# A change to a kernel

A Trainium2 kernel in raw Bass. Each change is traced through the code before it is run; then its result is given, and at the end why.

## The inputs

The reference program's inputs, by name, type and shape:

~~~text
L0_attn_a_x_in: float32 [8, 512, 128]
L0_attn_a_W_in: float32 [128, 256]
L0_attn_a_W_x: float32 [128, 160]
L0_attn_a_W_dt: float32 [128, 128]
L0_attn_a_b_dt: float32 [128]
L0_attn_a_A_log: float32 [128, 16]
L0_attn_a_D_param: float32 [128]
L0_attn_a_W_out: float32 [128, 128]
L0_attn_a_ln_g: float32 [128]
L0_attn_a_ln_b: float32 [128]
L0_attn_b_Wq: float32 [128, 128]
L0_attn_b_Wk: float32 [128, 128]
L0_attn_b_Wv: float32 [128, 128]
L0_attn_b_Wo: float32 [128, 128]
L0_attn_b_bo: float32 [128]
L0_ffn_w_gate: float32 [352, 128]
L0_ffn_w_up: float32 [352, 128]
L0_ffn_w_down: float32 [128, 352]
L1_attn_a_Wq: float32 [128, 1024]
L1_attn_a_Wk: float32 [128, 1024]
L1_attn_a_Wv: float32 [128, 1024]
L1_attn_a_Wo: float32 [1024, 128]
L1_attn_a_Wf: float32 [128, 16]
L1_attn_a_bf: float32 [16]
L1_attn_a_Wg: float32 [128, 1024]
L1_attn_a_qnw: float32 [1024]
L1_attn_a_knw: float32 [1024]
L1_attn_a_onw: float32 [64]
L1_attn_a_kconv_w: float32 [1024, 4]
L1_attn_a_vconv_w: float32 [1024, 4]
L1_attn_b_qkv_w: float32 [384, 128]
L1_attn_b_qkv_b: float32 [384]
L1_attn_b_out_w: float32 [128, 128]
L1_attn_b_out_b: float32 [128]
L1_ffn_weight: float32 [128, 128]
~~~

## The kernel

This version passes the check below. Parts that the changes do not touch are left out, as marked.

~~~python
from collections import namedtuple
from contextlib import ExitStack
import concourse.bass as bass
from concourse import mybir
F32 = mybir.dt.float32
BF16 = mybir.dt.bfloat16
I32 = mybir.dt.int32
ALU = mybir.AluOpType
ACT = mybir.ActivationFunctionType
AX_X = mybir.AxisListType.X
P = 128
D = 128
B = 8
T = 512
NT = T // P
N_STATE = 16
FF = 352
FQ = 16
FB = FF // FQ
# ... lines 20 to 22 left out
GA = HEADS_A // 2
TAPS = 4
HEADS_B = 16
# ... lines 26 to 30 left out
def wait_apart(engine, w, sem, value):
    engine.wait_ge(sem, value)
    engine.sem_inc(w.passed, 1)
def named(**items):
    return namedtuple("Named", items)(*items.values())
class Stage:
# ... lines 37 to 39 left out
        self.used = []
# ... lines 41 to 48 left out
    def sb(self, name, shape, dt=F32):
        return self.stack.enter_context(self.nc.sbuf_tensor(f"{self.name}_{name}", shape, dt))
    def ps(self, name, shape, dt=F32):
        return self.stack.enter_context(self.nc.psum_tensor(f"{self.name}_ps_{name}", shape, dt))
    def sems(self, names):
        found = {n: self.nc.alloc_semaphore(f"{self.name}_{n}") for n in names.split()}
        self.used += found.values()
        return named(**found)
    def block(self):
        return self.nc.Block(no_gpsimd_drain=True)
def layernorm_stage(nc, name, w, src, dst, residual=None):
    with Stage(nc, name) as st:
# ... lines 61 to 66 left out
        step = [st.sb(f"step{h}", [P, T]) for h in range(2)]
# ... lines 68 to 138 left out
def prepare_weights(nc, w):
    with Stage(nc, "prep") as st:
# ... lines 141 to 143 left out
        scale = st.sb("scale", [P, nblk])
# ... lines 145 to 150 left out
        bias_ps = st.ps("bias", [P, 1])
        tr = [st.ps(f"tr{k}", [P, 512]) for k in range(3)]
        s = st.sems("zero load step quant prod copied tr trc act")
        with st.block() as block:
# ... lines 155 to 165 left out
            def _(dve):
                n = 0
                def step(ins):
                    nonlocal n
                    n += 1
                    ins.then_inc(s.step, 1)
                    dve.wait_ge(s.step, n)
# ... lines 173 to 223 left out
def ssm_stages(nc, w, X, XN):
    with Stage(nc, "ssm") as outer:
# ... lines 226 to 230 left out
        with Stage(nc, "ssmf") as st:
            xps, zps, rps, dps, bps = (st.ps(n, [P, T]) for n in ("xps", "zps", "rps", "dps", "bps"))
# ... lines 233 to 331 left out
        with Stage(nc, "scan") as st:
# ... lines 333 to 335 left out
            cps = st.ps("c", [P, 2, T])
# ... lines 337 to 412 left out
        with Stage(nc, "ssmo") as st:
            ops = st.ps("out", [P, T])
# ... lines 415 to 438 left out
def ffn0_stages(nc, w, X, XN):
# ... lines 440 to 442 left out
    with Stage(nc, "ffn") as outer:
        XQ = outer.sb("xq", [P, B, T])
        with Stage(nc, "fx") as st:
            NB = NT * XB
            xc = [st.sb(f"xc{k}", [P, T]) for k in range(2)]
            tps = [st.ps(f"t{k}", [P, NB, FQ]) for k in range(2)]
            qps = [st.ps(f"q{k}", [P, T]) for k in range(2)]
            amax, scale, inv = ([st.sb(f"{n}{k}", [P, NB]) for k in range(2)] for n in ("amax", "scale", "inv"))
# ... lines 451 to 510 left out
        with Stage(nc, "fh") as st:
            xc = st.sb("xc", [P, T])
            gps = [st.ps(f"g{k}", [P, FF]) for k in range(2)]
# ... lines 514 to 517 left out
            amax, scale, inv = ([st.sb(f"{n}{k}", [P, FB]) for k in range(2)] for n in ("amax", "scale", "inv"))
# ... lines 519 to 604 left out
def linear_attention_stage(nc, w, X, XN):
    with Stage(nc, "la") as st:
        xc = st.sb("xc", [P, T])
        uT = st.sb("uT", [P, T])
        V = st.sb("v", [P, NT, P + 1])
# ... lines 610 to 618 left out
        with st.block() as block:
            def turn(pe, i, t):
                pe.wait_ge(s.yt, NT * i + t + 1)
                pe.wait_ge(s.x, i)
                pe.transpose(tps[:, t * P:(t + 1) * P], YT[t % 2][:, :], w.ident[:, :]).then_inc(s.t, 1)
            @block.tensor
            def _(pe):
                with pe.Fori(0, B) as i:
# ... lines 627 to 636 left out
                    for t in range(NT):
# ... lines 638 to 640 left out
                        for k in range(NT):
                            lhs = AT[k][:, (t - k) * P:(t - k + 1) * P] if k <= t else w.neg[:, :]
                            m = pe.matmul(yps[t % 2][:, :], lhs, V[:, k, :], start=(k == 0), stop=(k == NT - 1))
                        m.then_inc(s.y, 1)
                        if t:
                            turn(pe, i, t - 1)
                    turn(pe, i, NT - 1)
            @block.scalar
            def _(act):
                act.wait_ge(s.ones, 1)
                with act.Fori(0, B) as i:
                    act.wait_ge(s.a, NT * i)
                    act.wait_ge(s.v, i)
                    act.activation(xc[:, :], XN[:, i, :], ACT.Copy).then_inc(s.xc, 1)
                    act.wait_ge(s.u, i + 1)
                    act.activation(uT[:, :], ups[:, :], ACT.Copy).then_inc(s.uc, 1)
                    act.wait_ge(s.v, i + 1)
                    act.wait_ge(s.y, NT * i)
                    act.activation(V[:, :, 0:P], vps[:, :, :], ACT.Copy).then_inc(s.vc, 1)
                    for k in range(NT):
                        act.wait_ge(s.a, NT * i + k + 1)
                        act.wait_ge(s.mask, NT * i)
                        act.activation(AT[k][:, :], aps[k % 2][:, 0:T - k * P], ACT.Copy).then_inc(s.ac, 1)
            @block.gpsimd
            def _(pool):
                pool.memset(V[:, :, P:P + 1], 1.0).then_inc(s.ones, 1)
# ... lines 667 to 672 left out
            def _(dve):
                with dve.Fori(0, B) as i:
                    for t in range(NT):
                        n, k = NT * i + t, t % 2
                        dve.wait_ge(s.y, n + 1)
                        dve.tensor_scalar(rs[:, t:t + 1], yps[k][:, P:P + 1], 1e-5, None, ALU.add).then_inc(s.rs, 1)
# ... lines 679 to 684 left out
                    dve.scalar_tensor_tensor(X[:, i, :], tps[:, :], w.vecs[:, 2:3], X[:, i, :], ALU.add, ALU.add).then_inc(s.x, 1)
def ffn1_stage(nc, w, X, XN):
    with Stage(nc, "sf") as st:
        yps = [st.ps(f"y{k}", [P, T]) for k in range(2)]
        s = st.sems("y x")
        with st.block() as block:
            @block.tensor
            def _(pe):
                with pe.Fori(0, B // 2) as i:
                    for h in range(2):
                        pe.wait_ge(s.x, 2 * i)
                        pe.matmul(yps[h][:, :], w.signT[:, :], XN[:, 2 * i + h, :], start=True, stop=True).then_inc(s.y, 1)
            @block.vector
            def _(dve):
                with dve.Fori(0, B // 2) as i:
                    for h in range(2):
                        dve.wait_ge(s.y, 2 * i + h + 1)
                        dve.tensor_tensor(X[:, 2 * i + h, :], X[:, 2 * i + h, :], yps[h][:, :], ALU.add).then_inc(s.x, 1)
def forgetting_attention_stages(nc, w, X, XN):
    EXT = TAPS - 1
    with Stage(nc, "fa") as outer:
        NCUM3 = outer.sb("ncum3", [96, B, T], BF16)
        NCT = outer.sb("ncT", [P, B, NT, HEADS_A])
        with Stage(nc, "fg") as st:
# ... lines 709 to 712 left out
            ones = st.sb("ones", [96, T])
            s = st.sems("ones f ab e ln mn ng cum hi r1 mid r2 put t tc")
            with st.block() as block:
                @block.tensor
                def _(pe):
                    with pe.Fori(0, B) as i:
                        pe.wait_ge(s.mn, i)
                        pe.wait_ge(s.ab, i)
                        pe.matmul(fps[:, :], w.wf[:, :], XN[:, i, :], start=True, stop=True).then_inc(s.f, 1)
                        pe.wait_ge(s.cum, i + 1)
                        wait_apart(pe, w, s.tc, i)
                        for t in range(NT):
                            m = pe.transpose(tps[:, t, :], cum[0:HEADS_A, t * P:(t + 1) * P], w.ident[0:HEADS_A, 0:HEADS_A])
                        m.then_inc(s.t, 1)
                @block.scalar
                def _(act):
                    act.preload_act_table_set("natural_log_exp_and_others")
                    with act.Fori(0, B) as i:
                        act.wait_ge(s.f, i + 1)
                        act.wait_ge(s.e, i)
                        act.activation(ab[:, :], fps[:, :], ACT.Abs, bias=w.vecs[0:96, 3:4]).then_inc(s.ab, 1)
                        act.wait_ge(s.ab, i + 1)
                        act.wait_ge(s.ln, i)
                        act.activation(e[:, :], ab[:, :], ACT.Exp, scale=-1.0).then_inc(s.e, 1)
                        act.wait_ge(s.e, i + 1)
                        act.wait_ge(s.ng, i)
                        act.activation(ln[:, :], e[:, :], ACT.Ln, bias=w.one[0:96, 0:1]).then_inc(s.ln, 1)
                        act.wait_ge(s.t, i + 1)
                        act.activation(NCT[:, i, :, :], tps[:, :, :], ACT.Copy).then_inc(s.tc, 1)
                @block.vector
                def _(dve):
                    dve.memset(ones[:, :], 1.0).then_inc(s.ones, 1)
                    dve.wait_ge(s.ones, 1)
                    with dve.Fori(0, B) as i:
                        dve.wait_ge(s.ab, i + 1)
                        dve.wait_ge(s.ng, i)
                        dve.tensor_scalar(mn[:, :], fps[:, :], w.vecs[0:96, 3:4], 0.0, ALU.add, ALU.min).then_inc(s.mn, 1)
# ... lines 750 to 752 left out
                        dve.tensor_tensor(ng[:, :], ln[:, :], mn[:, :], ALU.subtract).then_inc(s.ng, 1)
# ... lines 754 to 756 left out
                        dve.tensor_tensor_scan(cum[:, :], ones[:, :], ng[:, :], 0.0, ALU.mult, ALU.add).then_inc(s.cum, 1)
                        dve.wait_ge(s.cum, i + 1)
                        dve.tensor_copy(NCUM3[:, i, :], cum[:, :]).then_inc(s.hi, 1)
                        dve.wait_ge(s.hi, i + 1)
                        dve.wait_ge(s.r2, i)
                        dve.tensor_tensor(r1[:, :], cum[:, :], NCUM3[:, i, :], ALU.subtract).then_inc(s.r1, 1)
                        dve.wait_ge(s.r1, i + 1)
                        dve.wait_ge(s.put, 2 * i)
                        dve.tensor_copy(mid[:, :], r1[:, :]).then_inc(s.mid, 1)
                        dve.wait_ge(s.mid, i + 1)
                        dve.tensor_tensor(r2[:, :], r1[:, :], mid[:, :], ALU.subtract).then_inc(s.r2, 1)
                        dve.tensor_copy(NCUM3[32:64, i, :], mid[32:64, :]).then_inc(s.put, 1)
                        dve.wait_ge(s.r2, i + 1)
                        dve.tensor_copy(NCUM3[64:96, i, :], r2[64:96, :]).then_inc(s.put, 1)
        Q, K, V, G = (outer.sb(n, [P, B, T]) for n in "QKVG")
        wp = outer.sb("wp", [P, 4, P])
        vec = outer.sb("vec", [P, 3 + 2 * TAPS])
        wo = outer.sb("wo", [P, P])
        selh = outer.sb("selh", [96, 2, P], BF16)
        qw = outer.sb("qw", [P, 1])
        with nc.Fori(0, GA) as g:
# ... lines 778 to 783 stand in the diff
        cps = [st.ps(f"c{k}", [P, T]) for k in range(2)]
        pad = [st.sb(f"pad{k}", [P, EXT + T]) for k in range(2)]
        acc = [[st.sb(f"a{j}{k}", [P, T]) for k in range(2)] for j in range(TAPS)]
        vs = st.sb("vs", [P, T])
        s = st.sems("w zero qw q g qc gout k kc a0 a1 a2 a3 silu vt out")
        with st.block() as block:
            @block.sync
            def _(sp):
                sp.dma_start(wp[:, :, :], w.wp_dram[g]).then_inc(s.w, 16)
                sp.dma_start(vec[:, :], w.vecg_dram[g]).then_inc(s.w, 16)
                sp.dma_start(wo[:, :], w.woa_dram[g]).then_inc(s.w, 16)
                sp.dma_start(selh[:, :, :], w.selh_dram[g]).then_inc(s.w, 16)
                sp.wait_ge(s.w, 64)
# ... lines 797 to 834 stand in the diff
                    pool.memset(pad[k][:, 0:EXT], 0.0).then_inc(s.zero, 1)
                pool.wait_ge(s.w, 64)
                pool.tensor_scalar(qw[:, :], vec[:, 0:1], DH_A ** -0.5, None, ALU.mult).then_inc(s.qw, 1)
                pool.wait_ge(s.qw, 1)
# ... lines 839 to 855 stand in the diff
        ms = [st.ps(f"ms{k}", [P, 2, T]) for k in range(2)]
        ln = [st.sb(f"ln{k}", [P, 2, T]) for k in range(2)]
        rr = [st.sb(f"rr{k}", [P, 2, T]) for k in range(2)]
        s = st.sems("sq ms ln r norm")
        with st.block() as block:
            @block.gpsimd
            def _(pool):
                with pool.Fori(0, B // 2) as i:
                    for h in range(2):
                        wait_apart(pool, w, s.ms, 2 * i)
                        for j, src in enumerate((Q, K)):
                            pool.tensor_tensor(sq[h][:, j, :], src[:, 2 * i + h, :], src[:, 2 * i + h, :], ALU.mult).then_inc(s.sq, 1)
                pool.wait_ge(s.sq, 2 * B)
            @block.tensor
# ... lines 870 to 879 left out
            def _(act):
                act.preload_act_table_set("natural_log_exp_and_others")
                with act.Fori(0, B // 2) as i:
                    for h in range(2):
# ... lines 884 to 886 left out
                        act.activation(ln[h][:, :, :], ms[h][:, :, :], ACT.Ln, bias=w.eps_rms[:, 0:1]).then_inc(s.ln, 1)
                    for h in range(2):
                        n = 2 * i + h
                        act.wait_ge(s.ln, n + 1)
                        act.wait_ge(s.norm, 4 * i)
                        act.activation(rr[h][:, :, :], ln[h][:, :, :], ACT.Exp, scale=-0.5).then_inc(s.r, 1)
            @block.vector
            def _(dve):
                with dve.Fori(0, B // 2) as i:
                    for h in range(2):
                        n = 2 * i + h
                        dve.wait_ge(s.r, n + 1)
                        for j, (src, wt) in enumerate(((Q, qw[:, 0:1]), (K, vec[:, 1:2]))):
                            x = src[:, 2 * i + h, :]
                            dve.scalar_tensor_tensor(x, x, wt, rr[h][:, j, :], ALU.mult, ALU.mult).then_inc(s.norm, 1)
def forget_attend(nc, w, X, Q, K, V, G, vec, wo, selh, NCUM3, NCT, g):
# ... lines 903 to 908 stand in the diff
        mhl = st.sb("mhl", [P, U, 2], BF16)
# ... lines 910 to 930 stand in the diff
                        if h == 0:
                            pe.wait_ge(s.lno, n)
                        pe.matmul(msps[64 * h:64 * h + 64, :], w.ones_out[:, h, :], osq[h][:, :], start=True, stop=True).then_inc(s.mso, 1)
                def project(n):
# ... lines 935 to 988 stand in the diff
                    act.wait_ge(s.mso, 2 * n + 2)
# ... lines 990 to 1069 stand in the diff
    with Stage(nc, "ra") as outer:
        parts = [[outer.sb(f"{n}{k}", [P, B, T], BF16) for k in range(3)] for n in "qk"]
        V = outer.sb("v", [P, B, T])
        with Stage(nc, "rp") as st:
            xc = st.sb("xc", [P, T])
            pps = [st.ps(f"p{k}", [P, T]) for k in range(4)]
            vps = st.ps("v", [P, T])
            ssps = st.ps("ss", [P, 2, T])
            ra, rb, rot, sq, cl, ln, r, un, d1, d2 = (st.sb(n, [P, 2, T]) for n in ("ra", "rb", "rot", "sq", "cl", "ln", "r", "un", "d1", "d2"))
            s = st.sems("xc p v vc ra rb rot sq ss cl ln r un hi d1 mid lo put")
            with st.block() as block:
                @block.sync
                def _(sp):
                    with sp.Fori(0, B) as i:
                        for part, done in enumerate((s.hi, s.mid, s.lo)):
# ... lines 1085 to 1089 left out
                def _(pe):
                    with pe.Fori(0, B) as i:
                        for k in range(4):
                            pe.wait_ge(s.ra, 2 * i)
                            pe.wait_ge(s.rb, 2 * i)
                            pe.matmul(pps[k][:, :], w.qk1[:, k, :], XN[:, i, :], start=True, stop=True).then_inc(s.p, 1)
# ... lines 1096 to 1106 left out
                def _(dve):
                    with dve.Fori(0, B) as i:
                        for j in range(2):
                            dve.wait_ge(s.p, 4 * i + 2 * j + 2)
                            dve.wait_ge(s.rot, i)
                            dve.scalar_tensor_tensor(ra[:, j, :], pps[2 * j][:, :], w.bqk[:, 2 * j:2 * j + 1], w.cos[:, :], ALU.add, ALU.mult).then_inc(s.ra, 1)
                            dve.scalar_tensor_tensor(rb[:, j, :], pps[2 * j + 1][:, :], w.bqk[:, 2 * j + 1:2 * j + 2], w.sin[:, :], ALU.add, ALU.mult).then_inc(s.rb, 1)
# ... lines 1114 to 1120 left out
                def _(act):
                    act.preload_act_table_set("natural_log_exp_and_others")
                    with act.Fori(0, B) as i:
                        act.wait_ge(s.v, i)
                        act.activation(xc[:, :], XN[:, i, :], ACT.Copy).then_inc(s.xc, 1)
                        act.wait_ge(s.rot, i + 1)
                        act.wait_ge(s.ss, i)
                        act.activation(sq[:, :, :], rot[:, :, :], ACT.Square).then_inc(s.sq, 1)
                        act.wait_ge(s.v, i + 1)
                        act.activation(V[:, i, :], vps[:, :], ACT.Copy).then_inc(s.vc, 1)
                        act.wait_ge(s.cl, i + 1)
                        act.wait_ge(s.r, i)
                        act.activation(ln[:, :, :], cl[:, :, :], ACT.Ln, scale=2.0 ** 30).then_inc(s.ln, 1)
                        act.wait_ge(s.ln, i + 1)
                        act.wait_ge(s.un, i)
                        act.activation(r[:, :, :], ln[:, :, :], ACT.Exp, scale=-0.5, bias=w.half30[:, 0:1]).then_inc(s.r, 1)
                @block.gpsimd
                def _(pool):
                    with pool.Fori(0, B) as i:
# ... lines 1140 to 1142 left out
                        pool.tensor_tensor(rot[:, :, :], ra[:, :, :], rb[:, :, :], ALU.add).then_inc(s.rot, 1)
                        wait_apart(pool, w, s.un, i + 1)
                        for j in range(2):
                            pool.tensor_copy(parts[j][0][:, i, :], un[:, j, :]).then_inc(s.hi, 1)
                        pool.wait_ge(s.hi, 2 * i + 2)
                        wait_apart(pool, w, s.lo, 2 * i)
                        for j in range(2):
                            m = pool.tensor_tensor(d1[:, j, :], un[:, j, :], parts[j][0][:, i, :], ALU.subtract)
# ... lines 1151 to 1155 left out
                        for j in range(2):
                            pool.tensor_tensor(parts[j][2][:, i, :], d1[:, j, :], parts[j][1][:, i, :], ALU.subtract).then_inc(s.lo, 1)
                    pool.wait_ge(s.lo, 2 * B)
        with Stage(nc, "rt") as st:
            GROUPS = HEADS_B // 4
            HALF = NT // 2
            order = ((0, 0), (0, 1), (1, 0), (1, 1), (0, 2), (2, 0))
            stack = [[st.sb(f"{n}{k}", [ROWS, HEADS_B, T], BF16) for k in range(1)] for n in "qk"]
            va = st.sb("va", [P, NT, HEADS_B, 32])
            pr = [[st.sb(f"p{h}{j}", [P, HALF, T]) for j in range(4)] for h in range(2)]
# ... lines 1166 to 1169 left out
            sps = [st.ps(f"s{k}", [P, HALF, T]) for k in range(2)]
            ops = [st.ps(f"o{k}", [P, T]) for k in range(2)]
            tps = st.ps("t", [P, NT, 4, 32])
            fps = st.ps("f", [P, T])
            s = st.sems("ones stack va sc exp pv osb t ri ot t2 otc f x")
            U = 2 * HEADS_B
            with st.block() as block:
                @block.sync
                def _(sp):
                    with sp.Fori(0, B) as i:
                        sp.wait_ge(s.sc, U * i)
                        for r, (kp, qp) in enumerate(order):
# ... lines 1182 to 1186 left out
                def _(pool):
                    pool.memset(va[:, :, :, :], 1.0).then_inc(s.ones, 1)
                    pool.wait_ge(s.ones, 1)
                    with pool.Fori(0, B) as i:
                        wait_apart(pool, w, s.pv, GROUPS * 2 * i)
                        for t in range(NT):
                            src = V[:, i, t * P:(t + 1) * P].rearrange("p (h c) -> p h c", c=DH_B)
                            pool.tensor_copy(va[:, t, :, 0:DH_B], src).then_inc(s.va, 1)
                    pool.wait_ge(s.va, NT * B)
                @block.tensor
                def _(pe):
                    with pe.Fori(0, B) as i:
                        def values(step):
                            q4, half = divmod(step, 2)
                            pe.wait_ge(s.exp, U * i + 4 * step + 4)
                            if half == 0:
                                pe.wait_ge(s.osb, GROUPS * i + max(q4 - 1, 0))
                            for t in range(HALF):
                                for j in range(4):
                                    m = pe.matmul(ops[q4 % 2][32 * j:32 * j + 32, :], va[:, HALF * half + t, 4 * q4 + j, :], pr[half][j][:, t, :],
                                                  start=(half == 0 and t == 0), stop=(half == 1 and t == HALF - 1))
                            m.then_inc(s.pv, 1)
                        def turn(q4):
                            pe.wait_ge(s.osb, GROUPS * i + q4 + 1)
                            pe.wait_ge(s.ot, GROUPS * i + q4)
                            for t in range(NT):
                                m = pe.transpose(tps[:, t, :, :].rearrange("p a b -> p (a b)"), osb[:, t * P:(t + 1) * P], w.ident[:, :])
                            m.then_inc(s.t, 1)
                        pe.wait_ge(s.stack, 16 * 2 * len(order) * (i + 1))
                        pe.wait_ge(s.va, NT * (i + 1))
                        for step in range(2 * GROUPS):
                            q4, half = divmod(step, 2)
                            for j in range(4):
                                u = 4 * step + j
                                pe.wait_ge(s.exp, U * i + max(u - 1, 0))
                                hd = 4 * q4 + j
                                for t in range(HALF):
                                    a = (HALF * half + t) * P
                                    m = pe.matmul(sps[u % 2][:, t, :], stack[1][0][:, hd, a:a + P], stack[0][0][:, hd, :], start=True, stop=True)
# ... lines 1226 to 1242 left out
                def _(act):
                    with act.Fori(0, B) as i:
                        for u in range(U):
                            step, j = divmod(u, 4)
# ... lines 1247 to 1268 left out
def hybrid_kernel(nc, d, out, stop=99):
    Stage.opened.clear()
    with Stage(nc, "w") as st:
        X = st.sb("X", [P, B, T])
        XN = st.sb("XN", [P, B, T])
# ... lines 1274 to 1283 left out
            tile(name, BF16 if name in ("selm", "mask_ts", "mask_st", "identb") else F32)
# ... lines 1285 to 1289 left out
        sems = st.sems("loaded passed")
# ... lines 1291 to 1323 left out
        lo, hi = stop if isinstance(stop, tuple) else (0, stop)
# ... lines 1325 to 1327 left out
def constants():
# ... lines 1329 to 1347 left out
    selh = np.zeros((GA, 96, 2, P), np.float32)
# ... lines 1349 to 1352 left out
    selm = np.zeros((4 * NT, 2 * NT, P), np.float32)
# ... lines 1354 to 1406 left out
~~~

## The check

Each version is built for the chip and then run in the instruction-level simulator with its race detector on. The run must end, and the outputs must be finite and agree with the reference within bounds. A version can fail by a data race, a semaphore race, a deadlock, NaN or inf, wrong values, a read of memory that it has not written, or a refusal by the build. The simulator fills memory that was never written with NaN and refuses most reads of bytes that still belong to an earlier tile.

## Change 1, to the kernel above

~~~diff
--- before.py
+++ after.py
@@ -778,6 +778,11 @@
             forget_project(nc, w, XN, Q, K, V, G, wp, vec, wo, selh, qw, g, EXT)
             forget_rms(nc, w, Q, K, V, vec, qw, g)
             forget_attend(nc, w, X, Q, K, V, G, vec, wo, selh, NCUM3, NCT, g)
+def pipeline(engine, step):
+    step(0, None)
+    with engine.Fori(1, B) as i:
+        step(i, i - 1)
+    step(None, B - 1)
 def forget_project(nc, w, XN, Q, K, V, G, wp, vec, wo, selh, qw, g, EXT):
     with Stage(nc, "fp") as st:
         qps, gps, vt = st.ps("q", [P, T]), st.ps("g", [P, T]), st.ps("vt", [P, T])
@@ -797,38 +802,44 @@
             @block.tensor
             def _(pe):
                 pe.wait_ge(s.w, 64)
-                with pe.Fori(0, B) as i:
+                def step(n, last):
                     for k in range(2):
-                        pe.wait_ge(s.kc, 2 * i + k)
-                        pe.matmul(cps[k][:, :], wp[:, 1 + k, :], XN[:, i, :], start=True, stop=True).then_inc(s.k, 1)
-                    pe.wait_ge(s.qc, i)
-                    pe.matmul(qps[:, :], wp[:, 0, :], XN[:, i, :], start=True, stop=True).then_inc(s.q, 1)
-                    pe.wait_ge(s.gout, i)
-                    pe.matmul(gps[:, :], wp[:, 3, :], XN[:, i, :], start=True, stop=True).then_inc(s.g, 1)
-                    pe.wait_ge(s.silu, 2 * i + 2)
-                    pe.wait_ge(s.out, i)
-                    for t in range(NT):
-                        m = pe.transpose(vt[:, t * P:(t + 1) * P], vs[:, t * P:(t + 1) * P], w.ident[:, :])
-                    m.then_inc(s.vt, 1)
+                        if n is not None:
+                            pe.wait_ge(s.kc, 2 * n + k)
+                            pe.matmul(cps[k][:, :], wp[:, 1 + k, :], XN[:, n, :], start=True, stop=True).then_inc(s.k, 1)
+                    if n is not None:
+                        pe.wait_ge(s.qc, n)
+                        pe.matmul(qps[:, :], wp[:, 0, :], XN[:, n, :], start=True, stop=True).then_inc(s.q, 1)
+                        pe.wait_ge(s.gout, n)
+                        pe.matmul(gps[:, :], wp[:, 3, :], XN[:, n, :], start=True, stop=True).then_inc(s.g, 1)
+                    if last is not None:
+                        pe.wait_ge(s.silu, 2 * last + 2)
+                        pe.wait_ge(s.out, last)
+                        for t in range(NT):
+                            m = pe.transpose(vt[:, t * P:(t + 1) * P], vs[:, t * P:(t + 1) * P], w.ident[:, :])
+                        m.then_inc(s.vt, 1)
+                pipeline(pe, step)
             @block.scalar
             def _(act):
                 act.wait_ge(s.zero, 2)
-                with act.Fori(0, B) as i:
+                def step(n, last):
                     for k in range(2):
-                        act.wait_ge(s.k, 2 * i + k + 1)
-                        act.wait_ge(s.a3, 2 * i + k)
-                        act.activation(pad[k][:, EXT:EXT + T], cps[k][:, :], ACT.Copy).then_inc(s.kc, 1)
-                        act.wait_ge(s.kc, 2 * i + k + 1)
-                        act.wait_ge(s.a1, 2 * i + k)
-                        act.activation(acc[0][k][:, :], pad[k][:, 0:T], ACT.Copy, scale=vec[:, 3 + TAPS * k:4 + TAPS * k]).then_inc(s.a0, 1)
-                    act.wait_ge(s.q, i + 1)
-                    act.activation(Q[:, i, :], qps[:, :], ACT.Copy).then_inc(s.qc, 1)
-                    act.wait_ge(s.g, i + 1)
-                    act.activation(G[:, i, :], gps[:, :], ACT.Silu).then_inc(s.gout, 1)
-                    for k in range(2):
-                        act.wait_ge(s.a3, 2 * i + k + 1)
-                        act.wait_ge(s.vt, i)
-                        act.activation(vs[:, :] if k else K[:, i, :], acc[3][k][:, :], ACT.Silu).then_inc(s.silu, 1)
+                        if n is not None:
+                            act.wait_ge(s.k, 2 * n + k + 1)
+                            act.wait_ge(s.a3, 2 * n + k)
+                            act.activation(pad[k][:, EXT:EXT + T], cps[k][:, :], ACT.Copy).then_inc(s.kc, 1)
+                            act.wait_ge(s.kc, 2 * n + k + 1)
+                            act.activation(acc[0][k][:, :], pad[k][:, 0:T], ACT.Copy, scale=vec[:, 3 + TAPS * k:4 + TAPS * k]).then_inc(s.a0, 1)
+                        if last is not None:
+                            act.wait_ge(s.a3, 2 * last + k + 1)
+                            act.wait_ge(s.vt, last)
+                            act.activation(vs[:, :] if k else K[:, last, :], acc[3][k][:, :], ACT.Silu).then_inc(s.silu, 1)
+                    if n is not None:
+                        act.wait_ge(s.q, n + 1)
+                        act.activation(Q[:, n, :], qps[:, :], ACT.Copy).then_inc(s.qc, 1)
+                        act.wait_ge(s.g, n + 1)
+                        act.activation(G[:, n, :], gps[:, :], ACT.Silu).then_inc(s.gout, 1)
+                pipeline(act, step)
             @block.gpsimd
             def _(pool):
                 for k in range(2):
@@ -839,17 +850,19 @@
             @block.vector
             def _(dve):
                 dve.wait_ge(s.w, 64)
-                with dve.Fori(0, B) as i:
-                    for k in range(2):
-                        n = 2 * i + k
-                        for j, (before, after) in enumerate(((s.a0, s.a1), (s.a1, s.a2), (s.a2, s.a3)), 1):
-                            tap = 3 + TAPS * k + j
-                            dve.wait_ge(before, n + 1)
-                            if j == 3:
-                                dve.wait_ge(s.silu, n)
-                            dve.scalar_tensor_tensor(acc[j][k][:, :], pad[k][:, j:j + T], vec[:, tap:tap + 1], acc[j - 1][k][:, :], ALU.mult, ALU.add).then_inc(after, 1)
-                    dve.wait_ge(s.vt, i + 1)
-                    dve.tensor_copy(V[:, i, :], vt[:, :]).then_inc(s.out, 1)
+                def step(n, last):
+                    if n is not None:
+                        for k in range(2):
+                            for j, (before, after) in enumerate(((s.a0, s.a1), (s.a1, s.a2), (s.a2, s.a3)), 1):
+                                tap = 3 + TAPS * k + j
+                                dve.wait_ge(before, 2 * n + k + 1)
+                                if j == 3:
+                                    dve.wait_ge(s.silu, 2 * n + k)
+                                dve.scalar_tensor_tensor(acc[j][k][:, :], pad[k][:, j:j + T], vec[:, tap:tap + 1], acc[j - 1][k][:, :], ALU.mult, ALU.add).then_inc(after, 1)
+                    if last is not None:
+                        dve.wait_ge(s.vt, last + 1)
+                        dve.tensor_copy(V[:, last, :], vt[:, :]).then_inc(s.out, 1)
+                pipeline(dve, step)
 def forget_rms(nc, w, Q, K, V, vec, qw, g):
     with Stage(nc, "fr") as st:
         sq = [st.sb(f"sq{k}", [P, 2, T]) for k in range(2)]
@@ -903,6 +916,7 @@
     U = 2 * NT
     with Stage(nc, "ft") as st:
         qn, kn = st.sb("qn", [P, T]), st.sb("kn", [P, T])
+        qm, km = st.sb("qm", [P, T], BF16), st.sb("km", [P, T], BF16)
         va = st.sb("va", [P, NT, 2, P])
         nc2 = st.sb("nc2", [P, NT, 2])
         nm = st.sb("nm", [P, U])
@@ -910,21 +924,57 @@
         mrow = st.sb("mrow", [2 * U, P], BF16)
         pr = [[st.sb(f"p{h}{t}", [P, T - t * P]) for t in range(NT)] for h in range(2)]
         osq = [st.sb(f"osq{h}", [P, T]) for h in range(2)]
-        lno, ro, on, og = (st.sb(n, [P, T]) for n in ("lno", "ro", "on", "og"))
+        ob, lno, ro, on, og = (st.sb(n, [P, T]) for n in ("ob", "lno", "ro", "on", "og"))
         mps = [st.ps(f"m{k}", [P, T]) for k in range(2)]
         rps = mps[1]
         sps = [st.ps(f"s{k}", [P, T]) for k in range(2)]
         ops = [st.ps(f"o{h}", [P, T]) for h in range(2)]
         msps, wps = st.ps("ms", [P, T]), st.ps("w", [P, T])
-        s = st.sems("ones load va ncs sm mx hi ml rt rc sc exp pv osq mso lno ro on og wo x")
-        def first(e, body):
-            body(e, 0, None)
-            with e.Fori(1, B) as i:
-                body(e, i, i - 1)
-            body(e, None, B - 1)
+        s = st.sems("ones load mload va ncs sm mx hi ml rt rc sc exp pv osq ob mso lno ro on og wo x")
+        def over(engine, step):
+            step(0, 1, None)
+            with engine.Fori(1, B - 1) as i:
+                step(i, i + 1, i - 1)
+            step(B - 1, None, B - 2)
+            step(None, None, B - 1)
         with st.block() as block:
             @block.tensor
             def _(pe):
+                def maximum(m, u):
+                    h, t = divmod(u, NT)
+                    width = (t + 1) * P
+                    if u == 0:
+                        pe.wait_ge(s.mload, 2 * m + 2)
+                        pe.wait_ge(s.mx, U * m)
+                    elif u == 1:
+                        pe.wait_ge(s.rc, m)
+                        pe.wait_ge(s.mx, U * m)
+                    else:
+                        pe.wait_ge(s.mx, U * m + u - 1)
+                    pe.matmul(mps[u % 2][:, 0:width], qm[64 * h:64 * h + 64, t * P:(t + 1) * P], km[64 * h:64 * h + 64, 0:width], start=True, stop=False)
+                    pe.matmul(mps[u % 2][:, 0:width], selh[:, h, :], NCUM3[:, m, 0:width], start=False, stop=False)
+                    pe.matmul(mps[u % 2][:, t * P:width], w.identb[:, :], w.mask_ts[:, :], start=False, stop=True).then_inc(s.sm, 1)
+                def turn(m):
+                    pe.wait_ge(s.ml, m + 1)
+                    pe.transpose(rps[:, :].bitcast(BF16)[0:2 * U, 0:P], mhl[:, :, :].rearrange("p a b -> p (a b)"), w.identb[:, :]).then_inc(s.rt, 1)
+                def scores(n, j):
+                    h, t = divmod(j, NT)
+                    width = T - t * P
+                    pe.wait_ge(s.exp, U * n + max(j - 1, 0))
+                    pe.matmul(sps[j % 2][:, 0:width], kn[64 * h:64 * h + 64, t * P:(t + 1) * P], qn[64 * h:64 * h + 64, t * P:T], start=True, stop=False)
+                    for t2 in range(t, NT):
+                        pe.matmul(sps[j % 2][:, (t2 - t) * P:(t2 - t + 1) * P], w.selm[:, h * NT + t2, :], mrow[:, :], start=False, stop=False)
+                    pe.matmul(sps[j % 2][:, 0:P], w.identb[:, :], w.mask_st[:, :], start=False, stop=True).then_inc(s.sc, 1)
+                def values(n, j):
+                    h, t = divmod(j, NT)
+                    pe.wait_ge(s.exp, U * n + j + 1)
+                    if t == 0:
+                        pe.wait_ge(s.ob, 2 * n)
+                        if j == 0:
+                            pe.wait_ge(s.va, 2 * n + 2)
+                    m = pe.matmul(ops[h][:, t * P:T], va[:, t, h, :], pr[h][t][:, :], start=(t == 0), stop=(t == NT - 1))
+                    if t == NT - 1:
+                        m.then_inc(s.pv, 1)
                 def squares(n):
                     for h in range(2):
                         pe.wait_ge(s.osq, 2 * n + h + 1)
@@ -935,54 +985,31 @@
                     pe.wait_ge(s.og, n + 1)
                     pe.wait_ge(s.x, n)
                     pe.matmul(wps[:, :], wo[:, :], og[:, :], start=True, stop=True).then_inc(s.wo, 1)
-                def body(e, n, last):
-                    if n is not None:
-                        pe.wait_ge(s.load, 2 * n + 2)
-                        for h in range(2):
-                            for t in range(NT):
-                                j = h * NT + t
-                                width = (t + 1) * P
-                                if j == 0:
-                                    pe.wait_ge(s.mx, U * n)
-                                elif j == 1:
-                                    pe.wait_ge(s.rc, n)
-                                else:
-                                    pe.wait_ge(s.mx, U * n + j - 1)
-                                pe.matmul(mps[j % 2][:, 0:width], high(qn[64 * h:64 * h + 64, t * P:(t + 1) * P]), high(kn[64 * h:64 * h + 64, 0:width]), start=True, stop=False)
-                                pe.matmul(mps[j % 2][:, 0:width], selh[:, h, :], NCUM3[:, n, 0:width], start=False, stop=False)
-                                pe.matmul(mps[j % 2][:, t * P:width], w.identb[:, :], w.mask_ts[:, :], start=False, stop=True).then_inc(s.sm, 1)
-                                if j == 1 and last is not None:
-                                    squares(last)
-                    if last is not None:
-                        if n is None:
+                def step(n, following, last):
+                    if n is None:
+                        squares(last)
+                        project(last)
+                        return
+                    pe.wait_ge(s.load, 2 * n + 2)
+                    pe.wait_ge(s.rc, n + 1)
+                    for j in range(U):
+                        scores(n, j)
+                        if j == 1 and last is not None:
                             squares(last)
-                        project(last)
-                    if n is not None:
-                        pe.wait_ge(s.ml, n + 1)
-                        pe.transpose(rps[:, :].bitcast(BF16)[0:2 * U, 0:P], mhl[:, :, :].rearrange("p a b -> p (a b)"), w.identb[:, :]).then_inc(s.rt, 1)
-                        pe.wait_ge(s.rc, n + 1)
-                        pe.wait_ge(s.va, 2 * n + 2)
-                        def values(j):
-                            h, t = divmod(j, NT)
-                            pe.wait_ge(s.exp, U * n + j + 1)
-                            if t == 0:
-                                pe.wait_ge(s.on, 2 * n)
-                            m = pe.matmul(ops[h][:, t * P:T], va[:, t, h, :], pr[h][t][:, :], start=(t == 0), stop=(t == NT - 1))
-                            if t == NT - 1:
-                                m.then_inc(s.pv, 1)
-                        for h in range(2):
-                            for t in range(NT):
-                                j = h * NT + t
-                                width = T - t * P
-                                pe.wait_ge(s.exp, U * n + max(j - 1, 0))
-                                pe.matmul(sps[j % 2][:, 0:width], kn[64 * h:64 * h + 64, t * P:(t + 1) * P], qn[64 * h:64 * h + 64, t * P:T], start=True, stop=False)
-                                for t2 in range(t, NT):
-                                    pe.matmul(sps[j % 2][:, (t2 - t) * P:(t2 - t + 1) * P], w.selm[:, h * NT + t2, :], mrow[:, :], start=False, stop=False)
-                                pe.matmul(sps[j % 2][:, 0:P], w.identb[:, :], w.mask_st[:, :], start=False, stop=True).then_inc(s.sc, 1)
-                                if j:
-                                    values(j - 1)
-                        values(U - 1)
-                first(pe, body)
+                        if j:
+                            values(n, j - 1)
+                        if 1 <= j <= 4 and following is not None:
+                            maximum(following, 2 * j - 2)
+                            maximum(following, 2 * j - 1)
+                        if j == 5 and last is not None:
+                            project(last)
+                    if following is not None:
+                        turn(following)
+                    values(n, U - 1)
+                for u in range(U):
+                    maximum(0, u)
+                turn(0)
+                over(pe, step)
             @block.scalar
             def _(act):
                 def tail(n):
@@ -990,80 +1017,96 @@
                     act.wait_ge(s.ro, n)
                     act.activation(lno[:, :], msps[:, :], ACT.Ln).then_inc(s.lno, 1)
                     act.wait_ge(s.lno, n + 1)
-                    act.wait_ge(s.on, 2 * n)
+                    act.wait_ge(s.on, n)
                     act.activation(ro[:, :], lno[:, :], ACT.Exp, scale=-0.5).then_inc(s.ro, 1)
-                def body(e, n, last):
-                    if last is not None:
+                def square(n, h):
+                    act.wait_ge(s.pv, 2 * n + h + 1)
+                    act.wait_ge(s.mso, 2 * n)
+                    act.activation(osq[h][:, :], ops[h][:, :], ACT.Square).then_inc(s.osq, 1)
+                def step(n, following, last):
+                    if n is None:
                         tail(last)
-                    if n is not None:
-                        act.wait_ge(s.rt, n + 1)
-                        act.wait_ge(s.sc, U * n)
-                        act.activation(mrow[:, :], rps[:, :].bitcast(BF16)[0:2 * U, 0:P], ACT.Copy).then_inc(s.rc, 1)
-                        act.wait_ge(s.ncs, n + 1)
-                        for h in range(2):
-                            for t in range(NT):
-                                act.wait_ge(s.sc, U * n + h * NT + t + 1)
-                                act.wait_ge(s.pv, 2 * n)
-                                act.activation(pr[h][t][:, :], sps[t % 2][:, 0:T - t * P], ACT.Exp, bias=nc2[:, t, h:h + 1]).then_inc(s.exp, 1)
-                        for h in range(2):
-                            act.wait_ge(s.pv, 2 * n + h + 1)
-                            act.wait_ge(s.mso, 2 * n)
-                            act.activation(osq[h][:, :], ops[h][:, :], ACT.Square).then_inc(s.osq, 1)
-                first(act, body)
+                        return
+                    act.wait_ge(s.rt, n + 1)
+                    act.wait_ge(s.sc, U * n)
+                    act.activation(mrow[:, :], rps[:, :].bitcast(BF16)[0:2 * U, 0:P], ACT.Copy).then_inc(s.rc, 1)
+                    act.wait_ge(s.ncs, n + 1)
+                    for j in range(U):
+                        h, t = divmod(j, NT)
+                        act.wait_ge(s.sc, U * n + j + 1)
+                        act.wait_ge(s.pv, 2 * n)
+                        act.activation(pr[h][t][:, :], sps[j % 2][:, 0:T - t * P], ACT.Exp, bias=nc2[:, t, h:h + 1]).then_inc(s.exp, 1)
+                        if j == 2 and last is not None:
+                            tail(last)
+                        if j == 5:
+                            square(n, 0)
+                    square(n, 1)
+                over(act, step)
             @block.vector
             def _(dve):
-                def tail(n):
-                    dve.wait_ge(s.ro, n + 1)
-                    dve.wait_ge(s.og, n)
-                    for h in range(2):
-                        r = slice(64 * h, 64 * h + 64)
-                        dve.scalar_tensor_tensor(on[r, :], ops[h][r, :], vec[r, 2:3], ro[r, :], ALU.mult, ALU.mult).then_inc(s.on, 1)
-                def add(n):
-                    dve.wait_ge(s.wo, n + 1)
-                    dve.tensor_tensor(X[:, n, :], X[:, n, :], wps[:, :], ALU.add).then_inc(s.x, 1)
-                def body(e, n, last):
+                def operands(m):
+                    dve.wait_ge(s.sm, U * m)
+                    dve.tensor_copy(qm[:, :], Q[:, m, :]).then_inc(s.mload, 1)
+                    dve.tensor_copy(km[:, :], K[:, m, :]).then_inc(s.mload, 1)
+                def maxima(m, first, end):
+                    for u in range(first, end):
+                        dve.wait_ge(s.sm, U * m + u + 1)
+                        dve.wait_ge(s.ml, m)
+                        dve.tensor_reduce(nm[:, u:u + 1], mps[u % 2][:, 0:(u % NT + 1) * P], AX_X, ALU.max, negate=True).then_inc(s.mx, 1)
+                def split(m):
+                    dve.wait_ge(s.mx, U * m + U)
+                    dve.wait_ge(s.rt, m)
+                    dve.tensor_copy(mhl[:, :, 0], nm[:, :]).then_inc(s.hi, 1)
+                    dve.wait_ge(s.hi, m + 1)
+                    dve.tensor_tensor(mhl[:, :, 1], nm[:, :], mhl[:, :, 0], ALU.subtract).then_inc(s.ml, 1)
+                def step(n, following, last):
                     if n is not None:
+                        dve.wait_ge(s.sc, U * n)
+                        dve.tensor_copy(kn[:, :], K[:, n, :]).then_inc(s.load, 1)
+                        dve.tensor_copy(qn[:, :], Q[:, n, :]).then_inc(s.load, 1)
                         dve.wait_ge(s.exp, U * n)
                         dve.tensor_copy(nc2[:, :, :], NCT[:, n, :, bass.ds(2 * g, 2)]).then_inc(s.ncs, 1)
-                        for j in range(U):
-                            t = j % NT
-                            dve.wait_ge(s.sm, U * n + j + 1)
-                            dve.wait_ge(s.ml, n)
-                            dve.tensor_reduce(nm[:, j:j + 1], mps[j % 2][:, 0:(t + 1) * P], AX_X, ALU.max, negate=True).then_inc(s.mx, 1)
-                            if j == 3 and last is not None:
-                                tail(last)
-                        dve.wait_ge(s.mx, U * n + U)
-                        dve.wait_ge(s.rt, n)
-                        dve.tensor_copy(mhl[:, :, 0], nm[:, :]).then_inc(s.hi, 1)
-                        dve.wait_ge(s.hi, n + 1)
-                        dve.tensor_tensor(mhl[:, :, 1], nm[:, :], mhl[:, :, 0], ALU.subtract).then_inc(s.ml, 1)
-                    elif last is not None:
-                        tail(last)
                     if last is not None:
-                        add(last)
-                first(dve, body)
+                        for h in range(2):
+                            r = slice(64 * h, 64 * h + 64)
+                            dve.wait_ge(s.osq, 2 * last + h + 1)
+                            dve.wait_ge(s.on, last)
+                            dve.tensor_copy(ob[r, :], ops[h][r, :]).then_inc(s.ob, 1)
+                    if following is not None:
+                        operands(following)
+                        maxima(following, 0, 4)
+                    if last is not None:
+                        dve.wait_ge(s.ro, last + 1)
+                        dve.wait_ge(s.ob, 2 * last + 2)
+                        dve.wait_ge(s.og, last)
+                        dve.scalar_tensor_tensor(on[:, :], ob[:, :], vec[:, 2:3], ro[:, :], ALU.mult, ALU.mult).then_inc(s.on, 1)
+                    if following is not None:
+                        maxima(following, 4, U)
+                        split(following)
+                    if last is not None:
+                        dve.wait_ge(s.wo, last + 1)
+                        dve.tensor_tensor(X[:, last, :], X[:, last, :], wps[:, :], ALU.add).then_inc(s.x, 1)
+                operands(0)
+                maxima(0, 0, U)
+                split(0)
+                over(dve, step)
             @block.gpsimd
             def _(pool):
                 pool.memset(va[:, :, 0, 64:P], 1.0).then_inc(s.ones, 1)
                 pool.memset(va[:, :, 1, 0:64], 1.0).then_inc(s.ones, 1)
                 pool.wait_ge(s.ones, 2)
-                def body(e, n, last):
+                def step(n, following, last):
                     if n is not None:
-                        wait_apart(pool, w, s.sc, U * n)
-                        pool.tensor_copy(qn[:, :], Q[:, n, :]).then_inc(s.load, 1)
-                        pool.tensor_copy(kn[:, :], K[:, n, :]).then_inc(s.load, 1)
                         wait_apart(pool, w, s.pv, 2 * n)
                         for h in range(2):
                             src = V[:, n, :].rearrange("p (t c) -> p t c", c=P)[:, :, 64 * h:64 * h + 64]
                             pool.tensor_copy(va[:, :, h, 64 * h:64 * h + 64], src).then_inc(s.va, 1)
                     if last is not None:
-                        pool.wait_ge(s.on, 2 * last + 2)
+                        pool.wait_ge(s.on, last + 1)
                         wait_apart(pool, w, s.wo, last)
                         pool.tensor_tensor(og[:, :], on[:, :], G[:, last, :], ALU.mult).then_inc(s.og, 1)
-                first(pool, body)
+                over(pool, step)
                 pool.wait_ge(s.og, B)
-def high(x):
-    return x.bitcast(BF16)[:, 1::2]
 def rope_attention_stages(nc, w, X, XN):
     ROWS = 6 * DH_B
     parts_dram = nc.dram_tensor("rope_parts", (3, 2, P, B, T), BF16, kind="Internal").ap()
~~~

### Trace

**Step 1. Hunks in order.**
- Hunk 1 adds `pipeline(engine, step)`: `step(0, None)`, a loop of `step(i, i - 1)` for i = 1..7, then `step(None, 7)`.
- Hunk 2, stage "fp", PE and ACT: PE issues the projections of n and the transposes of `last`. ACT interleaves, per k, the copy into `pad[k]`, tap 0 into `acc[0][k]`, and the Silu of `last` from `acc[3][k]`. The wait on `s.a1` is removed. Semaphores in the two steps: k, kc, a0, a3, silu, vt, out, q, qc, g, gout.
- Hunk 3, "fp" DVE: taps 1 to 3 of n, then the copy of `vt` into `V` for `last`.
- Hunk 4, "ft": new bf16 tiles `qm`, `km` [128, 512].
- Hunk 5: new tile `ob`, new semaphores `mload`, `ob`, schedule `over`; PE split into `maximum`, `turn`, `scores`, `values`.
- Hunk 6: PE `step` with a prologue of maxima for 0.
- Hunk 7: ACT, DVE and Pool reordered; the loads of `kn`, `qn` move from Pool to DVE; `on` becomes one instruction; `high` is removed.

**Step 2. The removed wait in "fp".** The old code had `act.wait_ge(s.a1, 2 * i + k)` before writing `acc[0][k]`. Can ACT now overwrite `acc[0][k]` while tap 1 of the previous trip still reads it? The copy into `pad[k]` just above has `act.wait_ge(s.a3, 2 * n + k)`. The earlier reader is the a1 instruction numbered 2(n-1)+k+1 = 2n+k-1. The a3 instruction of that number waited on a2, which waited on a1. Since 2n+k is at least 2n+k-1, the `s.a3` wait closes it.

**Step 3. PE in "fp", trip 0.** `step(0, None)`: `s.kc >= 0` and then matmul into `cps[0]`, giving k = 1; next `pe.wait_ge(s.kc, 1)`, met after ACT's copy for k = 0, then k = 2. The q and g matmuls wait for 0. In `step(1, 0)`, PE waits `s.kc >= 2` before the third k increment and `s.kc >= 3` before the fourth. The transposes wait for `s.silu >= 2`, after both projections. Nothing blocks PE before ACT and DVE are traced.

**Step 4. ACT and DVE in "fp", trip 0.** ACT `step(0, None)`:
- k = 0: `s.k >= 1`, `s.a3 >= 0`, copy to `pad[0]` (kc = 1), tap 0 (a0 = 1). `last is None`, so no Silu is issued.
- k = 1: `s.k >= 2`, then `s.a3 >= 1`.

DVE `step(0, None)`, k = 0: a1, a2, then for j = 3 `dve.wait_ge(s.silu, 0)`, met; a3 becomes 1. So ACT passes its k = 1 wait, copies `pad[1]` and raises a0 to 2. It then performs the Q copy and the G Silu, which increment `s.qc` and `s.gout`, not `s.silu`.

DVE goes on to k = 1: `s.a0 >= 2` met, a1 = 2, a2 = 2. For j = 3 the line is `dve.wait_ge(s.silu, 2 * n + k)` with n = 0, k = 1, that is `s.silu >= 1`. At this point `s.silu` is 0.

**Step 5. Who can raise `s.silu` to 1?** The only increments are on `act.activation(vs[:, :] if k else K[:, last, :], acc[3][k][:, :], ACT.Silu).then_inc(s.silu, 1)`, under `if last is not None`. The first is in ACT's `step(1, 0)`, k = 0. Before it in program order, under `if n is not None`, come `act.wait_ge(s.k, 3)` and `act.wait_ge(s.a3, 2 * n + k)` with n = 1, k = 0: `s.a3 >= 2`.

PE does supply the third k, since kc is 2. But a3 = 2 comes from DVE's trip 0, k = 1, j = 3, exactly the instruction held on `s.silu >= 1`. ACT is at `s.a3 >= 2` with a3 = 1; DVE is at `s.silu >= 1` with silu = 0. A wait holds all later instructions of its engine's own stream, and no other engine increments either semaphore in the printed code. This is a cycle.

In the passing code it did not arise: the two Silus of trip i followed in the same trip, so Silu 1 needed only a3 = 1 and released DVE's second a3.

**Step 6. Would a later trip be free of it?** For a middle trip n, suppose all earlier ones were complete. ACT issues the Silu of (n-1, 0), bringing silu to 2n-1, then waits for `s.a3 >= 2n+1` at k = 1. That is DVE's (n, 0), which waits for `s.silu >= 2n`, the Silu of (n-1, 1) that stands behind ACT's wait. The same cycle would recur. With n = 4: ACT wants a3 >= 9, DVE wants silu >= 8, silu is 7. Trip 0 already stops earlier.

**Step 7. Can an omitted line break the cycle?** The ACT and DVE blocks of "fp" stand whole in the diff. The Pool lines shown increment `zero` and `qw`, and the SP lines increment `w`. The stage's semaphores are fresh names from `st.sems`. No preset of silu is printed.

**Step 8. "ft" briefly: space and operands.** The additions are 1,024 + 1,024 + 2,048 bytes per partition, a small growth; the total cannot be formed. PSUM tiles remain 2 + 2 + 2 + 1 + 1 of one 2 KiB bank, the eight banks that the Trainium skill gives per partition. `qm`, `km` are written by DVE copies before `pe.wait_ge(s.mload, 2 * m + 2)`, and their bf16 product sits with bf16 `selh` and `NCUM3`. `ob` is an SBUF operand for `on`, all starting at partition 0.

**Step 9. "ft" ordering.** Is `km` rewritten under the previous maxima? `dve.wait_ge(s.sm, U * m)` asks for all of them. Are `ops` banks read by ACT's Square and DVE's copy together? The copy waits for `s.osq >= 2 * last + h + 1`, and the next `values` waits for `s.ob >= 2 * n`. For `mps[1]`, aliased as `rps`, `maximum(n + 1, 1)` waits `s.rc >= n + 1`. At n = 1, PE runs `squares(0)` after scores 1; ACT's tail after Exp 2 gets its mso = 2; `on` follows, then `og`, before PE's `project(0)` at j = 5. No cycle appears there.

**Step 10. Forecast.** The "fp" cycle is met in the first group, at trip 0, and depends on no timing: DVE waits for a Silu that ACT places behind a wait for DVE's next a3. Nothing found elsewhere comes before it. A hang or a deadlock report is expected.

Verdict before the run: it deadlocks (chance of passing: 3 in 100).

### Result

The version deadlocked.

~~~text
DeadlockException: Deadlock detected!
simulate(): machine quiescent with 20 timeline(s) still parked — deadlock:
  Core 0: DVE waits for ACT, ACT waits for DVE.
  The program has branches, so an instruction said to be still to come may never run.
  Core 0: DVE is stuck at I-3745 (TensorScalarPtr, kernel.py:861): fp1_silu (Sem115) is 0 and must be >= 1. ACT I-3687 (Activation, kernel.py:836) would add 1, but comes 5 instructions after I-3670, where ACT is stuck; 3 more instructions would add to it.
  Core 0: ACT is stuck at I-3670 (Activation, kernel.py:830): fp1_a3 (Sem114) is 1 and must be >= 2. DVE I-3738 (TensorScalarPtr, kernel.py:861) adds 1 on each pass of its loop, and DVE is stuck in that loop at I-3745; 3 more instructions would add to it.
  Core 0: PL is stuck at I-3802 (EventSe
~~~

## Trying a fix

Step 5 found it: DVE I-3745 (`fp1_silu` 0, needs 1) and ACT I-3670 (`fp1_a3` 1, needs 2); the message is cut at PL. Moving the Silus set it off. `acc[3][k]` needs only its last reader, count `2 * last + k + 1`; that wait keeps ACT's order.

~~~diff
--- before.py
+++ after.py
@@ -857,6 +857,6 @@
                                 tap = 3 + TAPS * k + j
                                 dve.wait_ge(before, 2 * n + k + 1)
-                                if j == 3:
-                                    dve.wait_ge(s.silu, 2 * n + k)
+                                if j == 3 and last is not None:
+                                    dve.wait_ge(s.silu, 2 * last + k + 1)
                                 dve.scalar_tensor_tensor(acc[j][k][:, :], pad[k][:, j:j + T], vec[:, tap:tap + 1], acc[j - 1][k][:, :], ALU.mult, ALU.add).then_inc(after, 1)
                     if last is not None:
~~~

Trip 0 overwrites no earlier `acc[3][k]`, so DVE reaches a3 = 2. Later, DVE's (n, 0) asks for silu 2n - 1, which ACT gives before it asks for a3 2n + 1; (n, 1) asks for 2n. Each count still covers the last Silu that read the tile. No space is added. The main risk is a fault in "ft", which this run never reached; its waits, recounted, show no cycle. Chance of passing: 88 in 100.

The patched version passed the check.

The run confirms that correcting the `s.silu` wait alone frees "fp", and that the fault in "ft" which the try named as its main risk did not show; the patched version was not run on a chip. The patch cures the fault: the third tap still waits for the Silu that last read its tile. It gives up no part of the change and no overlap. `act.wait_ge(s.a3, 2 * n + k)` and `pe.wait_ge(s.kc, 2 * n + k)` still ask for one use more than reuse needs, which is not a fault.

## Why change 1 failed

The deciding rule, from the code: a reuse wait needs the number of the last use of that same buffer. For buffer k in trip n that is 2(n - 1) + k + 1 = 2n + k - 1, so 2n + k asks for one use too many. Before the change ACT issued both Silus of a trip within that trip, and the extra one needed no tap that was waiting for it, so the excess was harmless.

A chip would hang too: each engine waits on a semaphore that only the other can raise, and the Trainium skill page "Debugging Trainium Hangs" names unsatisfiable waits as a cause.

The trace in hindsight. The forecast was right, by the right cause; steps 4 and 5 decided it. Step 6's recount for n = 4 holds under its supposition that earlier trips were complete. Step 2 is supported after the repair as well: the patched version keeps the `s.a3` wait it rests on, and passed the simulator without the `s.a1` wait. The pass also supports steps 8 and 9 on the "ft" stage, which the patch leaves alone; it settles nothing about a chip. Step 10's "first group" is likely, since the message names no group. The finding rested on no left-out line.

To carry over. When a consumer's step is moved to the next trip of a software pipeline, recompute every buffer-reuse wait from the number of the last use of that same buffer. A higher count is safe only where the extra increment does not itself depend on what that wait holds back. Run the first trip and a middle one with real counts to see whether an increment lies behind a wait that needs it.
